# A change to a kernel

A Trainium2 kernel in raw Bass. Each change is traced through the code before it is run; then its result is given, and at the end why.

## The inputs

From the reference program:

~~~python
kernel_name = 'mk_gnn_ffn_d1_gnn_r8_6ff0ff'
~~~

The reference program's inputs, by name, type and shape:

~~~text
x: float32 [6250, 512]
src: int32 [100000]
dst: int32 [100000]
edge_attr_8: float32 [100000, 8]
L0_gnn_W: float32 [512, 512]
L0_gnn_b: float32 [512]
L0_gnn_w_att_src: float32 [8, 64]
L0_gnn_w_att_dst: float32 [8, 64]
L0_ffn_Wa: float32 [3, 160, 160]
L0_ffn_ba: float32 [3, 160]
L0_ffn_Ws: float32 [3, 160, 160]
L0_ffn_bs: float32 [3, 160]
~~~

## The kernel

This version passes the check below. Parts that the changes do not touch are left out, as marked.

~~~python
import math
from contextlib import ExitStack
import concourse.bass as bass
import numpy as np
from concourse import mybir
F32 = mybir.dt.float32
I32 = mybir.dt.int32
BF16 = mybir.dt.bfloat16
ALU = mybir.AluOpType
ACT = mybir.ActivationFunctionType
AX = mybir.AxisListType.X
P = 128
N, D, HEADS, E = 6250, 512, 8, 100000
# ... lines 14 to 17 left out
NODES = NODE_TILES * P
ROWS = NODES + P
NOWHERE = NODES
DC = D // P
HALF = D // 2 + HEADS // 2
ROW = 2 * HALF
GROUP = 7
GROUP_EDGES = P * GROUP
GROUPS = -(-E // GROUP_EDGES)
EDGE_TILES = GROUPS * GROUP
SLOTS = 6
EARLY_GROUPS = 2
# ... lines 30 to 42 stand in the diff
SAFE_WIDTH = 64.0
GE = 160
REM = GE - P
# ... lines 46 to 48 left out
OPS_AT = 16
PAIRS = OPS_AT + 18
COMBOS = [(0, 0), (0, 1), (1, 0), (1, 1)]
OUTS = 6
CHUNK = 4
CHUNKS = NODE_TILES // CHUNK
# ... lines 55 to 86 left out
def wait_alone(eng, semaphore, value, went_on):
    eng.wait_ge(semaphore, value)
    eng.sem_inc(went_on, 1)
# ... lines 90 to 93 left out
def split3(vector, wait, d, whole, hi, mid, lo, rest):
    vector.tensor_copy(hi, whole).then_inc(d["hi"], 1)
    wait(d["hi"], 1)
    vector.tensor_tensor(rest, whole, hi, ALU.subtract).then_inc(d["rest"], 1)
# ... lines 98 to 102 left out
    vector.tensor_copy(lo, rest).then_inc(d["lo"], 1)
def gather_group(pool, t, keep, g, freed=None):
    for j in range(GROUP):
        if freed is not None:
            freed(j)
        pool.indirect_dma_start(
            out=keep["gathered"][:, g % SLOTS, j, :], out_offset=None, in_=t["h"][:, :],
            in_offset=bass.IndirectOffsetOnAxis(ap=keep["src"][:, g, j:j + 1], axis=0)
        ).then_inc(keep["s_g"][g % SLOTS], 16)
def project(nc, top, banks, t, keep):
    with ExitStack() as ctx:
        def sb(name, shape, dt=F32):
            return ctx.enter_context(nc.sbuf_tensor(name, shape, dt))
        def sem(name):
            return top.enter_context(nc.semaphore(name))
# ... lines 118 to 130 left out
        zeros = sb("zeros", [P, ROW])
# ... lines 132 to 146 left out
        spread = sb("spread", [P, SPREAD])
        early = sb("early", [P, 2 * HEADS])
        late = sb("late", [P, 2 * HEADS])
# ... lines 150 to 155 left out
        rel = keep["rel"][:, :].rearrange("p (g j) -> p g j", j=GROUP)
        bases = keep["bases"]
        s_wt = sem("wt_loaded")
        s_bias, s_both, s_ident = sem("bias_loaded"), sem("w_both_loaded"), sem("ident_loaded")
        s_edges, s_dist, s_nodes = sem("edge_arrays_loaded"), sem("dist_loaded"), sem("node_no_loaded")
        s_w1, s_mlp = sem("w1_loaded"), sem("mlp_weights_loaded")
        s_part, s_zero, s_eps = sem("part_set"), sem("zeros_set"), sem("eps_set")
        s_ztab = sem("zeros_stored")
        s_x = [sem(f"x_loaded{i}") for i in range(X)]
        s_xT = [sem(f"xT_loaded{i}") for i in range(X)]
        s_out = [sem(f"hrow_stored{i}") for i in range(R)]
        s_ptab = [sem(f"parts_stored{i}") for i in range(2)]
        names = "mean wc centre squares std rstd h pre leak row prod esrc edst kept split chain turn reach w1".split()
        d = {k: sem("pro_" + k) for k in names}
# ... lines 170 to 172 left out
        with nc.Block() as block:
            @block.sync
            def _(sp):
# ... lines 176 to 196 left out
                sp.dma_start(w_both[:, :, :], t["w_both"]).then_inc(s_both, 16)
                load(2)
                sp.dma_start(keep["ident"][:, :], t["ident"]).then_inc(s_ident, 16)
# ... lines 200 to 205 stand in the diff
                    if u >= 3:
                        store(u - 3)
                    if u >= 5 and (u - 5) % BATCH == BATCH - 1:
                        store_parts((u - 5) // BATCH)
                    if u == 2:
                        for name in ("src", "dst"):
# ... lines 212 to 219 stand in the diff
                        sp.dma_start(keep["dist"][:, some, :], t["dist"][:, some, :]).then_inc(s_dist, 16)
                    if u == 6 + DIST_PIECES:
                        sp.dma_start(w1_raw[:, :, :], t["w1"]).then_inc(s_w1, 16)
                        sp.dma_start(w1_pick[:, :], t["w1_pick"]).then_inc(s_w1, 16)
# ... lines 224 to 226 left out
                        for name in ("b2", "b3", "countdown", "fold"):
                            sp.dma_start(keep[name][:, :], t[name]).then_inc(s_mlp, 16)
                        sp.dma_start(keep["digits"][:, :, :], t["digits"]).then_inc(s_mlp, 16)
                store_parts(NODE_TILES // BATCH - 1)
# ... lines 231 to 237 stand in the diff
            def _(pool):
                nc.gpsimd.memset(part[:, :], 1.0 / D).then_inc(s_part, 1)
                nc.gpsimd.memset(eps[:, :], EPS).then_inc(s_eps, 1)
                nc.gpsimd.memset(zeros[:, :], 0.0).then_inc(s_zero, 1)
# ... lines 242 to 245 left out
                for n in range(NODE_TILES):
# ... lines 247 to 249 left out
                    pool.wait_ge(d["row"], n + 1)
                    for w in range(2):
# ... lines 252 to 258 stand in the diff
                    gather_group(pool, t, keep, g)
            @block.vector
            def _(dve):
# ... lines 262 to 264 left out
                def scale(n):
# ... lines 266 to 270 left out
                    nc.vector.scalar_tensor_tensor(
                        row_halves(hrow[:, n % R, :]), ps_h[n % B].rearrange("p (a d) -> p a d", a=2), rstd[:, n % X, :],
                        bias[:, :].rearrange("p (a d) -> p a d", a=2), ALU.mult, ALU.add).then_inc(d["pre"], 1)
# ... lines 274 to 278 left out
                def heads(n):
# ... lines 280 to 283 left out
                    nc.vector.tensor_reduce(keep["edst"][:, n * HEADS:(n + 1) * HEADS],
                                            prod[:, n % 2, 1, :].rearrange("p (h d) -> p h d", h=HEADS), AX,
                                            ALU.add).then_inc(d["edst"], 1)
                def split(b):
                    whole = keep["edst"][:, b * BATCH * HEADS:(b + 1) * BATCH * HEADS].rearrange("p (n h) -> p n h", h=HEADS)
                    hi, mid, lo = (parts3[:, b % 2, :, i, :] for i in range(3))
# ... lines 290 to 293 left out
                    nc.vector.tensor_copy(hi, whole).then_inc(d["split"], 1)
                    dve.wait_ge(d["split"], 5 * b + 1)
                    nc.vector.tensor_tensor(left, whole, hi, ALU.subtract).then_inc(d["split"], 1)
# ... lines 297 to 301 left out
                    nc.vector.tensor_copy(lo, left).then_inc(d["split"], 1)
                chained = 0
                def chain(ins):
                    nonlocal chained
                    chained += 1
                    ins.then_inc(d["chain"], 1)
                def after_chain():
                    dve.wait_ge(d["chain"], chained)
                def edges(step):
                    at = 2 * HEADS
# ... lines 312 to 314 left out
                        chain(nc.vector.tensor_copy(rel, keep["dst"][:, :, :]))
# ... lines 316 to 322 left out
                    elif step == 2:
                        after_chain()
                        chain(nc.vector.tensor_reduce(over[:, :], rel, AX, ALU.max))
                    elif step == 3:
                        chain(nc.vector.tensor_reduce(least[:, :], rel, AX, ALU.min))
                    elif step == 4:
                        after_chain()
                        chain(nc.vector.tensor_reduce(spread[:, at:at + 1], over[:, :], AX, ALU.max))
                        chain(nc.vector.tensor_reduce(spread[:, at + 1:at + 2], least[:, :], AX, ALU.min))
                        chain(nc.vector.tensor_reduce(spread[:, at + 2:at + 3], steps[:, :], AX, ALU.max))
                        chain(nc.vector.tensor_copy(spread[:, at + 3:at + 4], bases[:, 0:1]))
                        after_chain()
                        chain(nc.vector.tensor_tensor(over[:, 0:GROUPS - 1], over[:, 0:GROUPS - 1], steps[:, :],
                                                      ALU.subtract))
# ... lines 337 to 349 stand in the diff
                for c in range(DC):
                    dve.wait_ge(d["mean"], 1)
# ... lines 352 to 466 left out
def attend_any(nc, top, banks, t, keep, branch_semaphores):
    with ExitStack() as ctx:
        def sb(name, shape, dt=F32):
            return ctx.enter_context(nc.sbuf_tensor(name, shape, dt))
        def sem(name):
            branch_semaphores.append(top.enter_context(nc.semaphore(name)))
            return branch_semaphores[-1]
        before = sb("before", [P, P])
# ... lines 475 to 496 left out
        msg = sb("msg", [P, D])
        put_f = sb("put_f", [P, 1])
        zeros = sb("any_zeros", [P, ROW])
        maxima = sb("maxima", [P, NODE_TILES + 1, 2 * HEADS])
        src = keep["src"][:, :, :].rearrange("p g j -> p (g j)")
        dst = keep["dst"][:, :, :].rearrange("p g j -> p (g j)")
# ... lines 503 to 505 left out
        sums, weights = banks[3], banks[4]
        s_load, s_tables, s_blank, s_maxima = sem("edges_loaded"), sem("tables_set"), sem("zeros_blank"), sem("maxima_set")
        s_src, s_dst, s_dc, s_put = sem("src_idx_set"), sem("dst_idx_set"), sem("dcol_set"), sem("put_idx_set")
        s_pool_on = sem("pool_went_on")
# ... lines 510 to 512 left out
        done = {k: sem("any_" + k) for k in names}
        chain = "same earlier n_earlier put_f score e tile_max coef".split()
        s_chain = sem("any_chain")
        s_scaled = sem("any_scaled")
        with nc.Block() as block:
# ... lines 518 to 526 left out
            def _(pool):
                def gather(out, table, idx, semaphore):
                    pool.indirect_dma_start(out=out[:, :], out_offset=None, in_=table[:, :],
                                            in_offset=bass.IndirectOffsetOnAxis(ap=idx[:, :], axis=0)
                                            ).then_inc(semaphore, 16)
                def scatter(table, row, semaphore):
                    pool.indirect_dma_start(out=table[:, :],
                                            out_offset=bass.IndirectOffsetOnAxis(ap=put_idx[:, :], axis=0),
                                            in_=row[:, :], in_offset=None, bounds_check=ROWS - 1,
                                            oob_is_err=False).then_inc(semaphore, 16)
# ... lines 537 to 552 left out
            def _(dve):
# ... lines 554 to 561 left out
                for n in edge_turns(dve):
# ... lines 563 to 595 left out
                    for b in range(2):
                        last = nc.vector.tensor_tensor(
# ... lines 598 to 600 left out
                        if b == 0:
                            last.then_inc(done["masked"], 1)
                    last.then_inc(done["masked"], 1)
# ... lines 604 to 618 left out
                    nc.vector.tensor_tensor(wide(msg[:, :]), row_values(grow[:, :]), over_values(coef[:, :]), ALU.mult
                                            ).then_inc(done["msg"], 1)
                    dve.wait_ge(s_a, 16 * (n + 1))
                    nc.vector.tensor_tensor(row_values(arow[:, :]), row_values(arow[:, :]),
                                            over_values(exps[:, 0:HEADS]), ALU.mult).then_inc(s_scaled, 1)
                    nc.vector.tensor_tensor(row_heads(arow[:, :]), row_heads(arow[:, :]), by_half(exps[:, 0:HEADS]),
                                            ALU.mult).then_inc(s_scaled, 1)
                    dve.wait_ge(s_scaled, 2 * (n + 1))
                    dve.wait_ge(done["sums"], n + 1)
                    nc.vector.tensor_tensor(row_values(anew[:, :]), row_values(arow[:, :]), wide(sums[:, :]), ALU.add
                                            ).then_inc(done["anew"], 1)
                    nc.vector.tensor_tensor(row_heads(anew[:, :]), row_heads(arow[:, :]),
                                            by_half(weights[:, 0:HEADS]), ALU.add).then_inc(done["anew"], 1)
# ... lines 632 to 637 left out
            def _(pe):
                for n in edge_turns(pe):
# ... lines 640 to 643 left out
                    for h in range(HEADS):
                        k = h % (HEADS // 2)
                        last = nc.tensor.transpose(e_t[h // (HEADS // 2)][:, k * P:(k + 1) * P], e_wide[:, h, :],
                                                   keep["ident"][:, :])
                    last.then_inc(done["eT"], 1)
                    pe.wait_ge(done["msg"], n + 1)
                    nc.tensor.matmul(sums[:, :], same[:, :], msg[:, :], start=True, stop=True)
                    nc.tensor.matmul(weights[:, 0:HEADS], same[:, :], exps[:, HEADS:2 * HEADS], start=True,
                                     stop=True).then_inc(done["sums"], 1)
def attend_windows(nc, top, psum, t, keep, branch_semaphores):
    with ExitStack() as ctx:
        def sb(name, shape, dt=F32):
            return ctx.enter_context(nc.sbuf_tensor(name, shape, dt))
# ... lines 657 to 669 stand in the diff
        shift = sb("w_shift", [P, T, GROUP, HEADS])
# ... lines 671 to 682 stand in the diff
        wsum, stats, mean_var, std = keep["wsum"], keep["stats"], keep["mean_var"], keep["std"]
# ... lines 684 to 697 stand in the diff
            return member[:, g % M, j, :].bitcast(BF16).rearrange("p (c w) -> p c w", w=2)[:, :, 1]
        def rounds(lead, drain):
            for u in range(-lead, GROUPS + drain):
                yield u
        def stage(g, do):
            if 0 <= g < GROUPS:
                do(g)
        with nc.Block() as block:
            @block.sync
            def _(sp):
                def base_of(g):
                    return sp.value_load(keep["bases_int"][0:1, g:g + 1], min_val=0, max_val=NODES)
                def load_window(g):
                    base = base_of(g)
                    if g >= M:
                        sp.wait_ge(d["edge_dst"], g - M + 1)
                    sp.dma_start(window[:, g % M, :], t["shifts"][bass.ds(base, P), :]).then_inc(s_win[g % M], 16)
# ... lines 715 to 723 stand in the diff
                    for c in range(AHEAD):
                        rows = slice(c * CHUNK * P, (c + 1) * CHUNK * P)
# ... lines 726 to 753 stand in the diff
                    nc.vector.tensor_reduce(
                        at_dst[:, g % T, :, :], edge_dst(g).rearrange("p (j q c) -> p j c q", j=GROUP, q=3), AX, ALU.add
                    ).then_inc(d["at_dst"], 1)
                    dve.wait_ge(d["at_dst"], g + 1)
                    nc.vector.tensor_tensor(raised[:, :, :], at_dst[:, g % T, :, :], keep["reach"][:, 0:HEADS]
                                            .unsqueeze(1).to_broadcast([P, GROUP, HEADS]), ALU.add
                                            ).then_inc(d["raised"], 1)
                    dve.wait_ge(d["raised"], g + 1)
                    nc.vector.scalar_tensor_tensor(shift[:, g % T, :, :], raised[:, :, :], SLOPE, raised[:, :, :],
                                                   ALU.mult, ALU.max).then_inc(d["shift"], 1)
                def scores(g):
# ... lines 765 to 774 left out
                    if g >= T:
                        dve.wait_ge(d["ex"], g - T + 1)
                    nc.vector.tensor_tensor(diff[:, g % T, :, :], leaky[:, :, :], shift[:, g % T, :, :],
                                            ALU.subtract).then_inc(d["diff"], 1)
                def messages(g):
# ... lines 780 to 786 left out
                    for j in range(GROUP):
                        values = row_values(gathered[:, s, j, :])
                        nc.vector.tensor_tensor(
                            values, values, by_half(coef[:, j * HEADS:(j + 1) * HEADS]).unsqueeze(3)
                            .to_broadcast([P, 2, HEADS // 2, HD]), ALU.mult).then_inc(d["msg"], 1)
                def add_row(c, j):
# ... lines 793 to 802 left out
                    nc.vector.tensor_tensor(values, values, by_half(rsum[:, j, :]).unsqueeze(3)
                                            .to_broadcast([P, 2, HEADS // 2, HD]), ALU.mult).then_inc(fin["scaled"], 1)
                    dve.wait_ge(fin["scaled"], n + 1)
                    row = x[:, c, j, :].rearrange("p (a w) -> p a w", a=2)
                    nc.vector.tensor_tensor(row, row, row_halves(agg[:, j, :]), ALU.add).then_inc(fin["x1"], 1)
                    dve.wait_ge(fin["x1"], n + 1)
                    nc.vector.bn_stats(stats[:, j, :], x[:, c, j, :]).then_inc(fin["stats"], 1)
                def measure(c):
                    dve.wait_ge(fin["stats"], (c + 1) * CHUNK)
                    for j in range(CHUNK):
                        nc.vector.bn_aggr(mean_var[:, c, j, :], stats[:, j, :]).then_inc(fin["mean_var"], 1)
                def affine(c):
# ... lines 815 to 817 left out
                    nc.vector.scalar_tensor_tensor(offset[:, c, :], mean_var[:, c, :, 0], -1.0, rstd[:, c, :],
                                                   ALU.mult, ALU.mult).then_inc(fin["affine"], 1)
                    nc.vector.tensor_scalar_add(more[:, c, :], rstd[:, c, :], 1.0).then_inc(fin["affine"], 1)
                def front(u):
                    for c in range(AHEAD):
                        step = u - FRONT_ROUND - FRONT_STEP * c
# ... lines 824 to 826 left out
                            measure(c)
                        if step == 7:
# ... lines 829 to 844 stand in the diff
                    pe.wait_ge(d["member"], g + 1)
# ... lines 846 to 852 stand in the diff
                    pe.wait_ge(s_win[g % M], 16 * (g // M + 1))
                    if g >= 2:
# ... lines 855 to 861 stand in the diff
                        last = nc.tensor.matmul(sums_of(g)[:, a, :], member[:, g % M, j, :],
                                                gathered[:, g % S, j, a * HALF:(a + 1) * HALF], start=start, stop=stop)
                    return last
                def add_up(g):
# ... lines 866 to 889 stand in the diff
                    return nc.scalar.activation(out, in_, ACT.Copy)
                def exps(g):
                    act.wait_ge(d["diff"], g + 1)
                    nc.scalar.activation(rows_heads(gathered[:, g % S, :, :]), tiles_by_half(diff[:, g % T, :, :]),
                                         ACT.Exp).then_inc(d["ex"], 1)
                def turn_member(g):
# ... lines 896 to 907 stand in the diff
                        step = u - FRONT_ROUND - FRONT_STEP * c
                        if step == 5:
                            act.wait_ge(fin["mean_var"], (c + 1) * CHUNK)
                            nc.scalar.activation(std[:, c, :], mean_var[:, c, :, 1], ACT.Sqrt, bias=keep["eps"][:, 0:1]
                                                 ).then_inc(fin["std"], 1)
                        if step == 8:
                            act.wait_ge(fin["affine"], 2 * (c + 1))
                            for j in range(CHUNK):
# ... lines 916 to 918 left out
                copy(ident16[:, :], keep["ident"][:, :]).then_inc(s_i16, 1)
                for u in rounds(5, 2):
# ... lines 921 to 927 left out
def make_features(nc, dve, keep, spare, c, k):
    y, feats, flags, countdown, d = (keep[n] for n in ("y", "feats", "flags", "countdown", "d"))
    hits, best, first, ops_rest = (spare[n] for n in ("hits", "best", "first", "ops_rest"))
# ... lines 931 to 936 left out
    def spread(in_):
        return in_.unsqueeze(2).to_broadcast([P, k, 3, 2])
    codes = y[:, s, 0:k, X_OP_ADD:X_OP_SUB + 1]
    nc.vector.tensor_copy(ops(0), spread(codes)).then_inc(d["ops"], 1)
    for j in range(k):
        nc.vector.scalar_tensor_tensor(hits[:, j, :], y[:, s, j, 16:80], 0.5, countdown[:, :],
                                       ALU.is_gt, ALU.mult).then_inc(d["hits"], 1)
# ... lines 944 to 951 left out
    nc.vector.tensor_copy(ops(1), spread(ops_rest[:, 0:k, :])).then_inc(d["ops"], 1)
# ... lines 953 to 972 left out
def finish(nc, banks, t, keep, done):
    with ExitStack() as ctx:
        def sb(name, shape, dt=F32):
            return ctx.enter_context(nc.sbuf_tensor(f"{name}_after_{done}", shape, dt))
        C, X, A, R, F = CHUNK, X_SLOTS, AGG_SLOTS, OUT_SLOTS, 3
# ... lines 978 to 989 left out
        agg = [keep["agg_ahead"], from_ring(C, ROW)]
# ... lines 991 to 1000 left out
        ident16 = sb("fident16", [P, P], BF16)
# ... lines 1002 to 1023 left out
        s_i16, s_x, s_agg, s_out, d = (keep[n] for n in ("s_i16", "s_x", "s_agg", "s_out", "d"))
# ... lines 1025 to 1032 left out
        def rounds(lead, drain):
            return range(-lead, ALL + drain)
        def stage(c, do):
            if 0 <= c < ALL:
                do(c, size(c))
# ... lines 1038 to 1040 left out
        with nc.Block() as block:
            @block.sync
            def _(sp):
# ... lines 1044 to 1046 left out
                    rows = slice(c * C * P, (c * C + k) * P)
                    sp.dma_start(x(c)[:, 0:k, :], t["x"][rows, :].rearrange("(k p) n -> p k n", p=P)
                                 ).then_inc(s_x[c % X], 16)
# ... lines 1050 to 1055 stand in the diff
                def store(c, k):
                    sp.wait_ge(d["placed"], tiles(c + 1))
                    sp.wait_ge(d["tail"], TAIL_STEPS * (c + 1))
# ... lines 1059 to 1064 left out
                for c in rounds(4, 2):
                    front(c + 4, load_agg)
                    front(c + 4, load_x)
                    stage(c - 1, store)
# ... lines 1069 to 1071 left out
            def _(pool):
                def add_x(c, k):
                    pool.wait_ge(s_x[c % X], 16 * (c // X + 1))
                    for j in range(k):
                        pool.wait_ge(d["scaled"], tiles(c) + j + 1)
                        row = x(c)[:, j, :].rearrange("p (a w) -> p a w", a=2)
                        nc.gpsimd.tensor_tensor(row, row, row_halves(agg[c % A][:, j, :]), ALU.add).then_inc(d["x1"], 1)
                def choose(c, k):
# ... lines 1080 to 1083 left out
                    mark, add, sub = (flags[:, c % 2, 0:k, i] for i in range(3))
                    done = CHOOSE_STEPS * c
                    nc.gpsimd.tensor_tensor(picks[:, c % F, 0:k, 0], mark, add, ALU.mult).then_inc(d["choose"], 1)
                    nc.gpsimd.tensor_tensor(both[:, 0:k, 0], mark, sub, ALU.mult).then_inc(d["choose"], 1)
                    pool.wait_ge(d["choose"], done + 2)
                    nc.gpsimd.tensor_tensor(both[:, 0:k, 1], both[:, 0:k, 0], add, ALU.mult).then_inc(d["choose"], 1)
# ... lines 1090 to 1093 left out
                    nc.gpsimd.tensor_tensor(active[:, c % F, 0:k], picks[:, c % F, 0:k, 0], picks[:, c % F, 0:k, 1],
                                            ALU.add).then_inc(d["choose"], 1)
                    pool.wait_ge(d["choose"], done + 5)
                    nc.gpsimd.tensor_tensor(active2[:, c % F, 0:k], active[:, c % F, 0:k], active[:, c % F, 0:k],
                                            ALU.add).then_inc(d["choose"], 1)
# ... lines 1099 to 1160 left out
            def _(pe):
                def transpose(c, k):
                    pe.wait_ge(d["ops"], 5 * (c + 1))
                    pe.wait_ge(d["nibbles"], tiles(c + 1))
                    if c >= 1:
                        pe.wait_ge(d["featsT"], c)
                    for j in range(k):
                        last = nc.tensor.transpose(feats_t[0:PAIRS, j * P:(j + 1) * P], feats[:, c % 2, j, :],
                                                   ident16[:, :])
                    last.then_inc(d["feats_t"], 1)
# ... lines 1171 to 1184 left out
                def layer2_tiles(c, k):
                    w = k * P
                    for g in range(4):
                        part = slice(REM * g, REM * (g + 1))
                        last = nc.tensor.matmul(layer[g][:, 0:w], w2[part, 4 + g, :], h1[part, 4, 0:w], start=False,
                                                stop=True)
                    last.then_inc(d["mm2"], 1)
                    for g in range(4):
                        part = slice(REM * g, REM * (g + 1))
                        last = nc.tensor.matmul(layer[4][part, 0:w], w2[:, 8 + g, part], h1[:, g, 0:w], start=False,
# ... lines 1195 to 1206 left out
                def layer3_fold(c, k):
                    pe.wait_ge(d["outsT"], c + 1)
                    for j in range(k):
                        last = nc.tensor.matmul(y3[:, 8 * j:8 * j + 8], outsT[:, j * P:(j + 1) * P], fold[:, :],
# ... lines 1211 to 1319 left out
def program(nc, t):
    with ExitStack() as top:
        def sb(name, shape, dt=F32):
            return top.enter_context(nc.sbuf_tensor("k_" + name, shape, dt))
        keep = {
            "src": sb("src", [P, GROUPS, GROUP], I32),
            "dst": sb("dst", [P, GROUPS, GROUP], I32),
            "dist": sb("dist", [P, EDGE_TILES, HEADS]),
            "rel": sb("rel", [P, EDGE_TILES]),
            "bases": sb("bases", [P, GROUPS]),
# ... lines 1330 to 1339 left out
            "x_ahead": sb("x_ahead", [P, AHEAD, CHUNK, D]),
            "agg_ahead": sb("agg_ahead", [P, CHUNK, ROW]),
            "y": sb("y", [P, 2, CHUNK, HEAD]),
            "wsum": sb("wsum", [P, CHUNK, HEADS]),
            "stats": sb("fstats", [P, CHUNK, 6]),
            "mean_var": sb("fmean_var", [P, 2, CHUNK, 2]),
            "std": sb("fstd", [P, 2, CHUNK]),
            "rstd": sb("frstd", [P, 2, CHUNK]),
            "more": sb("more", [P, 2, CHUNK]),
            "offset": sb("offset", [P, 2, CHUNK]),
            "feats": sb("feats", [P, 2, CHUNK, PAIRS], BF16),
# ... lines 1351 to 1357 stand in the diff
        }
        psum = top.enter_context(nc.psum_tensor("bank", [P, 8, 512], F32))
        banks = [psum[:, i, :] for i in range(8)]
        t["h"] = nc.dram_tensor("table_h", (ROWS, ROW), F32).ap()
        t["agg"] = nc.dram_tensor("table_agg", (ROWS, ROW), F32).ap()
        t["maxima"] = nc.dram_tensor("table_maxima", (ROWS, 2 * HEADS), F32).ap()
        t["shifts"] = nc.dram_tensor("table_shifts", (ROWS, 3 * HEADS), BF16).ap()
# ... lines 1365 to 1371 stand in the diff
        names = ("wsum rsum scaled x1 stats mean_var std rstd affine y res ops nibbles best hits flags choose "
                 "feats_t featsT mm1 h1 mm2 h2 wide outsT y3 tail hot placed").split()
        keep["d"] = {k: sem("fin_" + k) for k in names}
        branch_semaphores = []
        keep["gathered"] = top.enter_context(nc.sbuf_tensor("gathered", [P, SLOTS, GROUP, ROW], F32))
# ... lines 1377 to 1381 left out
        with nc.Else():
            attend_windows(nc, top, psum, t, keep, branch_semaphores)
            finish(nc, banks, t, keep, AHEAD)
def layout(x, src, dst, edge_attr_8, L0_gnn_W, L0_gnn_b, L0_gnn_w_att_src, L0_gnn_w_att_dst,
# ... lines 1386 to 1414 left out
    for g, (net, pos) in enumerate(COMBOS):
        w, b = nets[net]
        last = slice(REM * g, REM * (g + 1))
        for part in range(3):
            rows = [(4 * part + pos, w[0][:, NIB_A]), (4 * part + 2 + pos, w[0][:, NIB_B]), (12 + part, b[0])]
            for i in range(3):
                at = OPS_AT + 6 * i + 2 * part
# ... lines 1422 to 1455 left out
~~~

## The check

Each version is built for the chip and then run in the instruction-level simulator with its race detector on. The run must end, and the outputs must be finite and agree with the reference within bounds. A version can fail by a data race, a semaphore race, a deadlock, NaN or inf, wrong values, a read of memory that it has not written, or a refusal by the build. The simulator fills memory that was never written with NaN and refuses most reads of bytes that still belong to an earlier tile. The race detector takes semaphore waits and drains, with what follows from them, as order. Queue order serves between TensorE's matmuls and transposes, except in the row-tile case below; on another engine it does not order a compute instruction's write after an earlier compute instruction's read, whatever the distance. It also counts as data races, when nothing orders them, two engines on one PSUM bank and 32-partition quadrant, reads included; two matmuls from different row tiles of one tiling mode into one bank and quadrant; and two Pool instructions in which different Q7 cores both read or both write the same 16 partitions, the cores being counted from each operand's start partition. A wait on an engine's compute instruction covers its earlier compute instructions. Most reads of SBUF or PSUM bytes last written under another tensor's name are refused, padding included.

## Change 1, to the kernel above

~~~diff
--- before.py
+++ after.py
@@ -30,13 +30,19 @@
 EARLY_TILES = 40
 BATCH = 7
 DIST_PIECES = 8
-MEASURES = 6
+MEASURES = 7
 AHEAD = 2
-READY = 60
-FRONT_ROUND = 68
+READY = 63
+FRONT_ROUND = 77
+REACH = 120
+COLS = REACH + 1
+SHARED = ((0, 64), (64, 96), (96, GROUPS))
+SHARED_ROUND = (68, 100)
+SHARED_BACK = (75, 107)
+LATE_CHUNK = 8
 FRONT_STEP = 12
 SPREAD = 2 * HEADS + MEASURES
-SPREAD_DONE = 20
+SPREAD_DONE = 21
 TINY = 1e-30
 FAR = 1 << 20
 LOWEST = -3e38
@@ -200,6 +206,7 @@
                 sp.wait_ge(s_zero, 1)
                 sp.dma_start(t["h"][NODES:ROWS, :], zeros[:, :]).then_inc(s_ztab, 16)
                 sp.dma_start(t["shifts"][NODES:ROWS, :], zeros[:, 0:3 * HEADS // 2].bitcast(BF16)).then_inc(s_ztab, 16)
+                sp.dma_start(t["agg"][0:1, :], zeros[0:1, :]).then_inc(s_ztab, 16)
                 for u in range(NODE_TILES + 3):
                     if u + 3 < NODE_TILES:
                         load(u + 3)
@@ -212,8 +219,8 @@
                             sp.dma_start(keep[name][:, :, :], t[name]).then_inc(s_edges, 16)
                         sp.dma_start(bases[:, :].bitcast(I32), t["first_dst"]).then_inc(s_edges, 16)
                         sp.dma_start(keep["node_no"][:, :], t["node_no"]).then_inc(s_nodes, 16)
-                        with nc.allow_non_contiguous_dma(reason="one column of node numbers"):
-                            sp.dma_start(keep["node_col"][:, :], t["node_no"][0:1, :].rearrange("o p -> p o")
+                        with nc.allow_non_contiguous_dma(reason="a column of first nodes"):
+                            sp.dma_start(keep["base_col"][:, :], t["dst"][0:1, :, 0:1].rearrange("o g j -> g (o j)")
                                          ).then_inc(s_nodes, 16)
                     if 6 <= u < 6 + DIST_PIECES:
                         some = slice((u - 6) * EDGE_TILES // DIST_PIECES, (u - 5) * EDGE_TILES // DIST_PIECES)
@@ -231,7 +238,7 @@
                 sp.wait_ge(s_dist, 16 * DIST_PIECES)
                 sp.wait_ge(s_mlp, 16 * 7)
                 sp.wait_ge(s_nodes, 32)
-                sp.wait_ge(s_ztab, 32)
+                sp.wait_ge(s_ztab, 48)
                 for b in range(NODE_TILES // BATCH - 2, NODE_TILES // BATCH):
                     sp.wait_ge(s_ptab[b % 2], filled(b, 2))
             @block.gpsimd
@@ -252,7 +259,7 @@
                         nc.gpsimd.tensor_tensor(wide(prod[:, n % 2, w, :]), row_values(hrow[:, n % R, :]),
                                                 wide(w_both[:, w, :]), ALU.mult).then_inc(d["prod"], 1)
                 pool.wait_ge(s_edges, 48)
-                pool.wait_ge(s_ztab, 32)
+                pool.wait_ge(s_ztab, 48)
                 for n in range(NODE_TILES - R, NODE_TILES):
                     pool.wait_ge(s_out[n % R], filled(n, R))
                 for g in range(EARLY_GROUPS):
@@ -337,13 +344,16 @@
                     elif step == 5:
                         after_chain()
                         chain(nc.vector.tensor_reduce(spread[:, at + 4:at + 5], over[:, 0:GROUPS - 1], AX, ALU.max))
-                        chain(nc.vector.tensor_scalar(spread[:, at:at + 1], spread[:, at:at + 1], -float(P - 1), None,
+                        chain(nc.vector.tensor_scalar(spread[:, at:at + 1], spread[:, at:at + 1], -float(REACH), None,
                                                       ALU.add))
                         chain(nc.vector.tensor_scalar(spread[:, at + 5:at + 6], bases[:, READY + 1:READY + 2], -1.0,
                                                       float(AHEAD * CHUNK * P), ALU.mult, ALU.add))
+                        late = SHARED[2][0]
+                        chain(nc.vector.tensor_scalar(spread[:, at + 6:at + 7], bases[:, late:late + 1], -1.0,
+                                                      float(LATE_CHUNK * CHUNK * P), ALU.mult, ALU.add))
                         chain(nc.vector.tensor_scalar(spread[:, at + 1:at + 2], spread[:, at + 1:at + 2], -1.0, None,
                                                       ALU.mult))
-                        chain(nc.vector.tensor_scalar(spread[:, at + 2:at + 3], spread[:, at + 2:at + 3], -float(P),
+                        chain(nc.vector.tensor_scalar(spread[:, at + 2:at + 3], spread[:, at + 2:at + 3], -float(REACH),
                                                       None, ALU.add))
                 def highest_of(first, last):
                     return esrc[:, first:last, :, :].rearrange("p n s h -> p (s h) n")
@@ -657,13 +667,13 @@
         def sem(name):
             return branch_semaphores.pop() if branch_semaphores else top.enter_context(nc.semaphore(name))
         S = SLOTS
-        M = 8
+        M = 7
         T = 4
         Q = 3
         PARTS = 3 * HEADS
         gathered, s_g = keep["gathered"], keep["s_g"]
-        member = sb("member", [P, M, GROUP, P])
-        memberT = sb("memberT", [P, T, GROUP, P], BF16)
+        member = sb("member", [P, M, GROUP, COLS])
+        memberT = sb("memberT", [COLS, T, GROUP, P], BF16)
         window = sb("window", [P, M, PARTS], BF16)
         at_dst = sb("at_dst", [P, T, GROUP, HEADS])
         raised = sb("w_raised", [P, GROUP, HEADS])
@@ -671,12 +681,16 @@
         score = sb("w_score", [P, GROUP, HEADS])
         leaky = sb("w_leaky", [P, GROUP, HEADS])
         diff = sb("w_diff", [P, T, GROUP, HEADS])
-        summed = sb("summed", [P, Q, ROW])
-        carried = sb("carried", [P, GROUPS - 1])
+        summed = sb("summed", [COLS, Q, ROW])
+        most = SHARED[0][1]
+        shared = sb("shared", [GROUPS, ROW])
+        shared_before = sb("shared_before", [GROUPS, ROW])
+        base_col = sb("base_col_f", [GROUPS, 1])
+        same_base = sb("same_base", [GROUPS, most])
         ident16 = sb("w_ident16", [P, P], BF16)
         member_t = psum[:, 4, :].bitcast(BF16)
         coef = psum[:, 6, 0:GROUP * HEADS]
-        node_no = psum[:, 6, GROUP * HEADS:GROUP * HEADS + P]
+        node_no = psum[:, 6, GROUP * HEADS:GROUP * HEADS + COLS]
         rsum = sb("rsum_ahead", [P, CHUNK, HEADS])
         spare = feature_spare(sb)
         x, agg, y = keep["x_ahead"], keep["agg_ahead"], keep["y"]
@@ -684,14 +698,22 @@
         rstd, more, offset = keep["rstd"], keep["more"], keep["offset"]
         fin = keep["d"]
         s_no_kept = sem("node_no_kept")
-        s_carried, s_i16 = sem("carried_set"), sem("w_ident16_set")
+        s_same, s_i16 = sem("same_base_set"), sem("w_ident16_set")
+        s_merged, s_whole, s_before = sem("shared_merged"), sem("shared_whole"), sem("shared_before_read")
+        s_back = keep["s_back"]
         s_pool_on = sem("w_pool_went_on")
         s_put = [sem(f"w_stored{i}") for i in range(Q)]
         s_win = [sem(f"w_window_loaded{i}") for i in range(M)]
         names = ("member member_t memberT edge_dst at_dst raised shift score leaky diff ex coef msg sums evac").split()
         d = {k: sem("w_" + k) for k in names}
         def sums_of(g):
-            return psum[:, 2 * (g % 2):2 * (g % 2) + 2, 0:HALF]
+            return psum[0:COLS, 2 * (g % 2):2 * (g % 2) + 2, 0:HALF]
+        def merged(i):
+            at = SHARED_ROUND[i] if i < 2 else GROUPS
+            lo, hi = SHARED[i]
+            return psum[lo:hi, 2 * (at % 2):2 * (at % 2) + 2, 0:HALF]
+        def stored(g):
+            return 32 * (g // Q + 1)
         def edge_dst(g):
             return psum[:, 5 if g % 2 else 7, 0:GROUP * PARTS]
         def member16(g, j):
@@ -715,9 +737,12 @@
                 def store(g):
                     base = base_of(g)
                     if g >= 1:
-                        sp.wait_ge(s_put[(g - 1) % Q], 16 * ((g - 1) // Q + 1))
+                        sp.wait_ge(s_put[(g - 1) % Q], stored(g - 1))
+                    sp.dma_start(shared_before[g:g + 1, :], t["agg"][bass.ds(base, 1), :]).then_inc(s_before, 16)
                     sp.wait_ge(d["evac"], g + 1)
-                    sp.dma_start(t["agg"][bass.ds(base, P), :], summed[:, g % Q, :]).then_inc(s_put[g % Q], 16)
+                    sp.dma_start(t["agg"][1:, :][bass.ds(base, REACH), :], summed[1:COLS, g % Q, :]
+                                 ).then_inc(s_put[g % Q], 16)
+                    sp.dma_start(shared[g:g + 1, :], summed[0:1, g % Q, :]).then_inc(s_put[g % Q], 16)
                 for u in rounds(6, 2):
                     stage(u + 6, load_window)
                     stage(u - 2, store)
@@ -726,28 +751,39 @@
                         if u == 20 + c:
                             sp.dma_start(x[:, c, :, :], t["x"][rows, :].rearrange("(k p) n -> p k n", p=P)
                                          ).then_inc(keep["s_x"][c], 16)
-                        if u == READY + 3 + FRONT_STEP * c:
+                        if u == FRONT_ROUND - 4 + FRONT_STEP * c:
                             if c == 0:
-                                sp.wait_ge(s_put[READY % Q], 16 * (READY // Q + 1))
+                                sp.wait_ge(s_back, 16)
                             else:
                                 sp.wait_ge(fin["x1"], CHUNK * c)
                             sp.dma_start(agg[:, :, :], t["agg"][rows, :].rearrange("(k p) n -> p k n", p=P)
                                          ).then_inc(keep["s_agg"][c], 16)
                 for g in range(GROUPS - Q, GROUPS):
-                    sp.wait_ge(s_put[g % Q], 16 * (g // Q + 1))
+                    sp.wait_ge(s_put[g % Q], stored(g))
             @block.gpsimd
             def _(pool):
+                def put_shared(i):
+                    lo, hi = SHARED[i]
+                    wait_alone(pool, s_whole, i + 1, s_pool_on)
+                    pool.indirect_dma_start(
+                        out=t["agg"][:, :], out_offset=bass.IndirectOffsetOnAxis(ap=keep["base_col"][lo:hi, :], axis=0),
+                        in_=shared[lo:hi, :], in_offset=None, bounds_check=ROWS - 1, oob_is_err=False
+                    ).then_inc(s_back, 16)
                 for g in range(EARLY_GROUPS, GROUPS):
                     gather_group(pool, t, keep, g, None if g < S else (
                         lambda j: wait_alone(pool, d["sums"], (g - S) * GROUP + j + 1, s_pool_on)))
+                    for i in range(2):
+                        if g == SHARED_BACK[i]:
+                            put_shared(i)
+                put_shared(2)
             @block.vector
             def _(dve):
                 def make_member(g):
                     if g >= M:
                         dve.wait_ge(d["sums"], GROUP * (g - M + 1))
                     nc.vector.tensor_tensor(
-                        member[:, g % M, :, :], node_no.unsqueeze(1).to_broadcast([P, GROUP, P]),
-                        keep["rel"][:, g * GROUP:(g + 1) * GROUP].unsqueeze(2).to_broadcast([P, GROUP, P]),
+                        member[:, g % M, :, :], node_no.unsqueeze(1).to_broadcast([P, GROUP, COLS]),
+                        keep["rel"][:, g * GROUP:(g + 1) * GROUP].unsqueeze(2).to_broadcast([P, GROUP, COLS]),
                         ALU.is_equal).then_inc(d["member"], 1)
                 def look_up(g):
                     dve.wait_ge(d["edge_dst"], g + 1)
@@ -829,16 +865,33 @@
                             affine(c)
                         if step == 10:
                             make_features(nc, dve, keep, spare, c, CHUNK)
-                nc.vector.tensor_copy(node_no, keep["node_no"][:, :]).then_inc(s_no_kept, 1)
-                nc.vector.scalar_tensor_tensor(carried[:, :], keep["bases"][:, 0:GROUPS - 1], keep["node_col"][:, 0:1],
-                                               keep["bases"][:, 1:], ALU.add, ALU.is_equal).then_inc(s_carried, 1)
+                def whole_shared(i):
+                    lo, hi = SHARED[i]
+                    dve.wait_ge(s_merged, i + 1)
+                    dve.wait_ge(s_before, 16 * hi)
+                    nc.vector.tensor_tensor(shared[lo:hi, :].rearrange("p (a w) -> p a w", a=2), merged(i),
+                                            shared_before[lo:hi, :].rearrange("p (a w) -> p a w", a=2), ALU.add
+                                            ).then_inc(s_whole, 1)
+                def same_bases():
+                    nc.vector.tensor_copy(base_col[:, :], keep["base_col"][:, :]).then_inc(s_same, 1)
+                    dve.wait_ge(s_same, 1)
+                    for lo, hi in SHARED:
+                        nc.vector.tensor_scalar(same_base[lo:hi, 0:hi - lo], keep["bases"][lo:hi, lo:hi],
+                                                base_col[lo:hi, 0:1], None, ALU.is_equal).then_inc(s_same, 1)
+                nc.vector.tensor_copy(node_no, keep["node_no"][:, 0:COLS]).then_inc(s_no_kept, 1)
                 dve.wait_ge(s_no_kept, 1)
                 for u in rounds(5, 0):
                     stage(u, scores)
                     stage(u + 1, look_up)
                     stage(u + 5, make_member)
                     stage(u, messages)
+                    if u == READY:
+                        same_bases()
+                    for i in range(2):
+                        if u == SHARED_ROUND[i]:
+                            whole_shared(i)
                     front(u)
+                whole_shared(2)
             @block.tensor
             def _(pe):
                 def transpose(g):
@@ -846,7 +899,7 @@
                     if g >= 1:
                         pe.wait_ge(d["memberT"], g)
                     for j in range(GROUP):
-                        last = nc.tensor.transpose(member_t[:, j * P:(j + 1) * P], member16(g, j), ident16[:, :])
+                        last = nc.tensor.transpose(member_t[0:COLS, j * P:(j + 1) * P], member16(g, j), ident16[:, :])
                     last.then_inc(d["member_t"], 1)
                 def at_edges(g):
                     pe.wait_ge(d["memberT"], g + 1)
@@ -855,7 +908,7 @@
                         pe.wait_ge(d["at_dst"], g - 1)
                     for j in range(GROUP):
                         last = nc.tensor.matmul(edge_dst(g)[:, j * PARTS:(j + 1) * PARTS], memberT[:, g % T, j, :],
-                                                window[:, g % M, :], start=True, stop=True)
+                                                window[0:COLS, g % M, :], start=True, stop=True)
                     last.then_inc(d["edge_dst"], 1)
                 def add_tile(g, j, start, stop):
                     for a in range(2):
@@ -866,24 +919,28 @@
                     pe.wait_ge(d["member"], g + 1)
                     if g >= 2:
                         pe.wait_ge(d["evac"], g - 1)
-                    for j in range(GROUP - 1):
+                    for i in range(2):
+                        if g == SHARED_ROUND[i]:
+                            merge(i)
+                            pe.wait_ge(s_whole, i + 1)
+                    for j in range(GROUP):
                         pe.wait_ge(d["msg"], g * GROUP + j + 1)
-                        add_tile(g, j, j == 0, False).then_inc(d["sums"], 1)
-                def add_carried(g):
-                    if g >= 1:
-                        pe.wait_ge(d["evac"], g)
-                        for a in range(2):
-                            nc.tensor.matmul(sums_of(g)[0:1, a, :], carried[:, g - 1:g],
-                                             summed[:, (g - 1) % Q, a * HALF:(a + 1) * HALF], start=False, stop=False)
-                    pe.wait_ge(d["msg"], (g + 1) * GROUP)
-                    add_tile(g, GROUP - 1, False, True).then_inc(d["sums"], 1)
+                        add_tile(g, j, j == 0, j == GROUP - 1).then_inc(d["sums"], 1)
+                def merge(i):
+                    lo, hi = SHARED[i]
+                    pe.wait_ge(s_same, 1 + len(SHARED))
+                    pe.wait_ge(s_put[(hi - 1) % Q], stored(hi - 1))
+                    for a in range(2):
+                        last = nc.tensor.matmul(merged(i)[:, a, :], same_base[lo:hi, 0:hi - lo],
+                                                shared[lo:hi, a * HALF:(a + 1) * HALF], start=True, stop=True)
+                    last.then_inc(s_merged, 1)
                 pe.wait_ge(s_i16, 1)
-                pe.wait_ge(s_carried, 1)
-                for u in rounds(5, 1):
+                for u in rounds(5, 0):
                     stage(u + 3, at_edges)
                     stage(u + 5, transpose)
-                    stage(u - 1, add_carried)
                     stage(u, add_up)
+                pe.wait_ge(d["evac"], GROUPS)
+                merge(2)
             @block.scalar
             def _(act):
                 def copy(out, in_):
@@ -896,12 +953,12 @@
                     act.wait_ge(d["member_t"], g + 1)
                     if g >= T:
                         act.wait_ge(d["edge_dst"], g - T + 1)
-                    copy(memberT[:, g % T, :, :], member_t[:, 0:GROUP * P].rearrange("p (j c) -> p j c", j=GROUP)
+                    copy(memberT[:, g % T, :, :], member_t[0:COLS, 0:GROUP * P].rearrange("p (j c) -> p j c", j=GROUP)
                          ).then_inc(d["memberT"], 1)
                 def evacuate(g):
                     act.wait_ge(d["sums"], GROUP * (g + 1))
                     if g >= Q:
-                        act.wait_ge(s_put[g % Q], 16 * (g // Q))
+                        act.wait_ge(s_put[g % Q], stored(g - Q))
                     copy(summed[:, g % Q, :].rearrange("p (a w) -> p a w", a=2), sums_of(g)).then_inc(d["evac"], 1)
                 def front(u):
                     for c in range(AHEAD):
@@ -1050,6 +1107,8 @@
                 def load_agg(c, k):
                     if c >= A:
                         sp.wait_ge(d["x1"], tiles(c - A + 1))
+                    if done and c >= LATE_CHUNK:
+                        sp.wait_ge(keep["s_back"], 16 * len(SHARED))
                     rows = slice(c * C * P, (c * C + k) * P)
                     sp.dma_start(agg[c % A][:, 0:k, :], t["agg"][rows, :].rearrange("(k p) n -> p k n", p=P)
                                  ).then_inc(s_agg[c % A], 16)
@@ -1351,7 +1410,7 @@
             "flags": sb("flags", [P, 2, CHUNK, 3]),
             "reach": sb("reach", [P, 2 * HEADS]),
             "node_no": sb("node_no", [P, P]),
-            "node_col": sb("node_col", [P, 1]),
+            "base_col": sb("base_col", [GROUPS, 1], I32),
             "general": sb("general", [P, 1], I32),
             "ident": top.enter_context(nc.sbuf_tensor("ident", [P, P], F32)),
             "edst": top.enter_context(nc.sbuf_tensor("edst", [P, NODE_TILES * HEADS], F32)),
@@ -1365,7 +1424,7 @@
         keep["s_g"] = [top.enter_context(nc.semaphore(f"gathered{i}")) for i in range(SLOTS)]
         def sem(name):
             return top.enter_context(nc.semaphore(name))
-        keep["s_i16"] = sem("fin_ident16_set")
+        keep["s_i16"], keep["s_back"] = sem("fin_ident16_set"), sem("shared_put_back")
         keep["s_x"] = [sem(f"chunk_x_loaded{i}") for i in range(X_SLOTS)]
         keep["s_agg"] = [sem(f"chunk_agg_loaded{i}") for i in range(AGG_SLOTS)]
         keep["s_out"] = [sem(f"out_stored{i}") for i in range(OUT_SLOTS)]
~~~

### Trace

1. The diff, in order.
- Constants: MEASURES 7, REACH 120, COLS 121, SHARED (0,64), (64,96), (96,112), merge rounds 68 and 100, put-back rounds 75 and 107, FRONT_ROUND 77.
- `project`: a zero row into `t["agg"][0:1]`; `base_col` loaded instead of `node_col`; `s_ztab` waits rise to 48; one more measure, on `bases[96]`.
- `attend_windows` buffers: M 8 to 7; `member`, `memberT` and `summed` are 121 wide; new `shared`, `shared_before`, `base_col_f`, `same_base`; `carried` is gone.
- SP `store`: three DMAs, on `s_before` and `s_put` (32 a group).
- Pool: `put_shared` scatters, on `s_back`.
- DVE: `same_bases`, `whole_shared`. PE: `merge` replaces `add_carried`. ACT: 121 partitions and `stored()`.
- `finish.load_agg`: waits `s_back` 48 from chunk 8 on. `program`: `base_col`, `s_back`.

2. Sizes. E = 100000 and 896 edges a group give GROUPS = 112. ROW = 520, HALF = 260. `member` goes from 8·7·128·4 = 28672 to 7·7·121·4 = 23716 bytes, 4956 fewer. `shared` and `shared_before` add 4160, `same_base` 256, `base_col_f` 4, and `carried` gives back 444. SBUF shrinks by about 980 bytes. In bank 6, 56 + 121 floats fit 512. Semaphores grow by about three; the total is not printed.

3. Are the operands of `merge` legal? For i=1 the stationary operand is `same_base[64:96, 0:32]`, the moving one is `shared[64:96, ...]`, and the output is `psum[64:96]`. Starts 0, 64 and 96 are tile positions. The output is 260 fp32 in one bank. For i=2, K = M = 16 at 96. The DVE operands of `whole_shared` start on the same partition. Legal.

4. First writers. `same_bases` at u = 63 writes `same_base[lo:hi, 0:hi-lo]`, exactly what `merge` reads, and `pe.wait_ge(s_same, 1 + len(SHARED))` counts 1 + 3 = 4. `shared_before[0]` reads `agg[base_0]`; row 0 was zeroed and SP waits `s_ztab` 48 before the window stage. Later bases lie in rows base+1 to base+120 of the preceding store, since the step measure uses REACH. Nothing unwritten is read on that path.

5. PSUM at the merge. merge(0) uses banks 0 and 1 (68 is even). `pe.wait_ge(d["evac"], g - 1)` is 67 there, so ACT has read group 66 out of those banks. Then `pe.wait_ge(s_whole, 1)` keeps add_up(68) off until DVE has read them. Rounds 100 and 112 are also even; before merge(2) stands `pe.wait_ge(d["evac"], GROUPS)`. No bank conflict.

6. Can the stall deadlock? PE at 68 needs store(63), which SP issues at u = 65 after load_window(71), which waits edge_dst 65. PE gave that in round 61. DVE reaches `whole_shared(0)` after messages(68), and its make_member(73) needs sums of group 66 only. SP at u = 73 waits `s_back` 16; Pool reaches put_shared(0) after gather_group(75), which needs sums through group 69. PE reaches that with windows already loaded through group 79. At round 100, store(95) falls at SP u = 97, in time by the same arithmetic. No cycle appears.

7. `s_put` counts. store(g) waits store(g-1) at 32·((g-1)//3+1). Both DMAs of a group must land before that value, and the next group on the slot is issued only after it. stored(63) = 704 = 22·32. Each value has one meaning.

8. `s_before` counts. `shared_before[g:g + 1, :]` adds 16 to one semaphore for every group. DVE waits `dve.wait_ge(s_before, 16 * hi)`, 1024 for hi = 64. May increments from groups 64 and later meet this? SP issues the read for 64 after `sp.wait_ge(s_put[(g - 1) % Q], stored(g - 1))`, which is store(63). No line of SP waits for `s_before`, so the read for 63 need not have finished by a wait on its own semaphore.

9. Is group 64's read held behind DVE's wait by another line? SP's store(64) needs store(63) and later evac(65), not `s_whole`. merge(0) needs store(63) too. So at the wait for 1024, the reads for 64, 65 and 66 may already be in flight; evac(67) may pass before merge(0) blocks PE, and the read for 68 may start too. Their increments go to the same counter.

10. Does the later store on the SP queue imply that the earlier read is complete? The Trainium skill's DMA page says completion is not FIFO per issuing engine, and that two DMAs in flight sharing a semaphore can let a wait pass before the earlier has landed. A strongly ordered increment does order writes of one SDMA engine, so on the same engines the [1,520] store could follow the [1,520] read; but no wait of SP names this read's count on `s_before`. Other streams in the code use rings (`s_win[g % M]`, `s_put[g % Q]`, `s_agg[c % A]`). The wait for 1024 can thus be met by different increments; the one for 1536 (hi = 96) has the same fault. The last, 1792, is the full total and is sound.

11. Data side. If the wait passes early and the later store does not cover the read, DVE reads `shared_before[63]` unordered with its DMA. This would be the same fault seen as data.

12. `s_back`. SP waits 16 at u = 73; put_shared(1) comes only after merge(1), hence after store(95), which SP issues later. That count is sound. In `finish`, chunks 2 to 7 wait nothing on `s_back`, only `if done and c >= LATE_CHUNK`. Chunk 7 (rows 3584 to 4095) holds rows that put_shared(1) scatters. No printed line waits for 32. Gathers for groups 108 to 111 follow it on the Pool queue and are awaited. This is a second, later exposure, unless the awaited gathers or the end of the block cover it.

13. Values. Equal bases inside one range are summed by `same_base`; duplicates scatter equal data. Chunks 0 and 1 end at row 1023, and the measure on `bases[64]` keeps them inside groups 0 to 63. The arithmetic closes.

14. Weighing. The `s_before` wait at round 68 comes well before chunk 7's load, and holds on every schedule as an unordered pair of increments on one counter. It should be reported as a semaphore race. The doubt is whether the checker lets a later DMA of the same queue cover an earlier one; that would close step 11 and step 12.

Verdict before the run: it fails with a semaphore race (chance of passing: 36 in 100).

### Result

The version was refused by the build.

~~~text
AssertionError: indirect_dma_start: the index AP on k_base_col can start at SBUF partition 64, but it must start at partition 0. The chip reads the indices correctly only from there. Put the indices in a tile or slice that starts at partition 0, such as idx[:n]. This check applies only to the index AP.
  line 1442, in program: attend_windows(nc, top, psum, t, keep, branch_semaphores)
  line 763, in attend_windows: @block.gpsimd
  line 777, in _: put_shared(i)
  line 768, in put_shared: pool.indirect_dma_start(
~~~

## Trying a fix

The build refuses the index operand: `keep["base_col"][lo:hi, :]` starts at partition 64 for `SHARED[1]`, and indices must start at partition 0. `put_shared(2)` would repeat the slip at 96. The change's scatter line sets it off; step 3 checked only `merge` and `whole_shared`. A repair has to supply each range's bases from partition 0; here that is one column per range, loaded from `t["dst"]`. `base_col` stays for `same_bases`, which needs partitions lo to hi. The semaphore `s_ztab` carries the loads because the diff prints its waits.

Behind the refusal stand the faults of steps 8 to 10: unordered reads on `s_before`. SP must wait for each read before the next; Pool is given a wait for each scatter too.

~~~diff
--- before.py
+++ after.py
@@ -208,4 +208,8 @@
                 sp.dma_start(t["shifts"][NODES:ROWS, :], zeros[:, 0:3 * HEADS // 2].bitcast(BF16)).then_inc(s_ztab, 16)
                 sp.dma_start(t["agg"][0:1, :], zeros[0:1, :]).then_inc(s_ztab, 16)
+                with nc.allow_non_contiguous_dma(reason="columns of first nodes"):
+                    for i, (lo, hi) in enumerate(SHARED):
+                        sp.dma_start(keep["put_col"][0:hi - lo, i:i + 1],
+                                     t["dst"][0:1, lo:hi, 0:1].rearrange("o g j -> g (o j)")).then_inc(s_ztab, 16)
                 for u in range(NODE_TILES + 3):
                     if u + 3 < NODE_TILES:
@@ -239,5 +243,5 @@
                 sp.wait_ge(s_mlp, 16 * 7)
                 sp.wait_ge(s_nodes, 32)
-                sp.wait_ge(s_ztab, 48)
+                sp.wait_ge(s_ztab, 16 * (3 + len(SHARED)))
                 for b in range(NODE_TILES // BATCH - 2, NODE_TILES // BATCH):
                     sp.wait_ge(s_ptab[b % 2], filled(b, 2))
@@ -260,5 +264,5 @@
                                                 wide(w_both[:, w, :]), ALU.mult).then_inc(d["prod"], 1)
                 pool.wait_ge(s_edges, 48)
-                pool.wait_ge(s_ztab, 48)
+                pool.wait_ge(s_ztab, 16 * (3 + len(SHARED)))
                 for n in range(NODE_TILES - R, NODE_TILES):
                     pool.wait_ge(s_out[n % R], filled(n, R))
@@ -739,4 +743,5 @@
                     if g >= 1:
                         sp.wait_ge(s_put[(g - 1) % Q], stored(g - 1))
+                        sp.wait_ge(s_before, 16 * g)
                     sp.dma_start(shared_before[g:g + 1, :], t["agg"][bass.ds(base, 1), :]).then_inc(s_before, 16)
                     sp.wait_ge(d["evac"], g + 1)
@@ -765,7 +770,10 @@
                 def put_shared(i):
                     lo, hi = SHARED[i]
+                    if i >= 1:
+                        wait_alone(pool, s_back, 16 * i, s_pool_on)
                     wait_alone(pool, s_whole, i + 1, s_pool_on)
                     pool.indirect_dma_start(
-                        out=t["agg"][:, :], out_offset=bass.IndirectOffsetOnAxis(ap=keep["base_col"][lo:hi, :], axis=0),
+                        out=t["agg"][:, :],
+                        out_offset=bass.IndirectOffsetOnAxis(ap=keep["put_col"][0:hi - lo, i:i + 1], axis=0),
                         in_=shared[lo:hi, :], in_offset=None, bounds_check=ROWS - 1, oob_is_err=False
                     ).then_inc(s_back, 16)
@@ -1412,4 +1420,5 @@
             "node_no": sb("node_no", [P, P]),
             "base_col": sb("base_col", [GROUPS, 1], I32),
+            "put_col": sb("put_col", [SHARED[0][1], len(SHARED)], I32),
             "general": sb("general", [P, 1], I32),
             "ident": top.enter_context(nc.sbuf_tensor("ident", [P, P], F32)),
~~~

Every index slice now starts at partition 0, and both waits on `s_ztab` ask for the full 96. Read g follows read g-1's completion, so the counts 1024 and 1536 have one meaning. Scatter 2 follows scatter 1, so Pool leaves the block with scatter 1 landed. The new tile takes 12 bytes a partition. The main risks are the semaphore total, which is not printed, and a race detector that takes a scatter as touching the whole table; passing remains somewhat more likely than not. Chance of passing: 62 in 100.

The patched version passed the check.

The run confirms that the build accepts `put_col`; the patched version was not run on a chip. The patch cures the refusal and keeps the split merge. No run tested the added waits on `s_before` alone, so "must" and "stand the faults" are not proven by a run. Scatter 1 already followed scatter 0, since SP waits for `s_back` 16 at u = 73 and issues store(95) later, so the added wait for i = 1 brings no new order. That left-out lines hold no other wait on `s_ztab` is a guess.

## Why change 1 failed

The rule comes from the message and concerns the index operand alone: its indices are read correctly only from the first partition, so the data operand `shared[lo:hi, :]` may keep its start. Before the change, the printed indirect DMAs took `keep["src"][:, g, j:j + 1]`, `idx[:, :]` and `put_idx[:, :]`, whole in the partition dimension. Row lo + k of `shared` still meets the base of group lo + k.

On a chip. The build refuses this version, so no program exists and nothing reaches a chip.

The trace in hindsight. It went wrong by omission: step 3 closed with "Legal" for `merge` and `whole_shared`, and no step took up the index operand of the scatter. Steps 6 and 12 met `put_shared` only for its order and its count. Step 2 also left out `window`, which loses one slot of 24 bf16 values, 48 bytes, so its items give 1028 bytes and not 980; nothing turned on that. Step 4 puts every later base in a row of the preceding store, which is false where two neighbouring bases are equal; that row was written earlier, so its conclusion stands. Step 13 closes too early: it takes equal bases inside one range only. If groups 63 and 64 had one base, `shared_before[64]` would be read before scatter 0, and scatter 1 would overwrite the sum of group 63; no printed line excludes that, in the patched version either. `keep["base_col"][lo:hi, :]` was the only printed index AP with another start.

The forecast rested on the shared counter `s_before` of steps 8 to 10. That fault was not run alone: the build refused first, and the patched version waits for each read before the next. For chunk 7 in step 12, Pool waits in the patched version for scatter 1 before it issues scatter 2, and the rest relies on the end of the block holding back `finish`, which no printed line shows.

To carry over. When a change adds an indirect DMA over a range of partitions, evaluate the start partition of its index AP for every range, apart from that of its data operand. The message requires 0 for the index AP.
